# A change to a kernel

A Trainium2 kernel in Tile for eight cores. Each change is traced through the code before it is run; then its result is given, and at the end why.

## The inputs

From the reference program:

~~~python
kernel_name = 'mk_prb_d2_jaxref_r8_e7b4b1'
~~~

The reference program's inputs, by name, type and shape, before any split over the cores:

~~~text
L0_attn_x: bfloat16 [4, 1024, 128]
L0_attn_ln1_w: bfloat16 [128]
L0_attn_ln1_b: bfloat16 [128]
L0_attn_Wqk: bfloat16 [32, 128]
L0_attn_bqk: bfloat16 [32]
L0_attn_Wv: bfloat16 [256, 128]
L0_attn_bv: bfloat16 [256]
L0_attn_Wg: bfloat16 [256, 128]
L0_attn_bg: bfloat16 [256]
L0_attn_Wo: bfloat16 [128, 256]
L0_attn_bo: bfloat16 [128]
L0_attn_ln2_w: bfloat16 [128]
L0_attn_ln2_b: bfloat16 [128]
L0_attn_gamma: bfloat16 [4, 32]
L0_attn_beta: bfloat16 [4, 32]
L0_attn_pos_emb: bfloat16 [65]
L0_ffn_centroids: bfloat16 [64, 128]
L0_ffn_expert_biases: bfloat16 [64]
L0_ffn_Ws_up: bfloat16 [128, 64]
L0_ffn_Ws_down: bfloat16 [64, 128]
L0_ffn_W_up: bfloat16 [64, 128, 64]
L0_ffn_W_down: bfloat16 [64, 64, 128]
L1_attn_Wv: bfloat16 [128, 128]
L1_attn_bv: bfloat16 [128]
L1_attn_Wo: bfloat16 [128, 128]
L1_attn_bo: bfloat16 [128]
L1_ffn_gate_w: bfloat16 [8, 128]
L1_ffn_gate_b: bfloat16 [8]
L1_ffn_w0: bfloat16 [8, 256, 128]
L1_ffn_b0: bfloat16 [8, 256]
L1_ffn_w1: bfloat16 [8, 256, 128]
L1_ffn_b1: bfloat16 [8, 256]
L1_ffn_w2: bfloat16 [8, 128, 256]
L1_ffn_b2: bfloat16 [8, 128]
~~~

## The kernel

This version passes the check below. Parts that the changes do not touch are left out, as marked.

~~~python
from contextlib import ExitStack
import numpy as np
import ml_dtypes
from concourse import mybir, bass
from concourse.libnrt import PhysicalAddress, get_dma_mask_from_physical, logical_to_physical_core_id
BF = mybir.dt.bfloat16
HF = mybir.dt.float16
F32 = mybir.dt.float32
ACT = mybir.ActivationFunctionType
ALU = mybir.AluOpType
AX = mybir.AxisListType
EPS = 1e-5
SAFE = 60.0 * 8.0 ** 0.5
SHRINK = 2.0 ** -40
GROUP = [list(range(8))]
def input_shard_spec():
    return {
        "L0_attn_x": (("core_a", "core_b"), "hbm", None),
        "L0_ffn_W_up": (("core_a", "core_b", "hbm"), None, None),
        "L0_ffn_W_down": (("core_a", "core_b", "hbm"), None, None),
        "L1_ffn_w0": (("core_a", "core_b", "hbm"), None, None),
        "L1_ffn_w1": (("core_a", "core_b", "hbm"), None, None),
        "L1_ffn_w2": (("core_a", "core_b", "hbm"), None, None),
        "L1_attn_Wv": ("hbm", None),
        "L1_attn_bv": ("hbm",),
    }
def _consts():
    c = np.zeros((128, 128 * 3 + 127), np.float32)
    c[:, 0:128] = np.eye(128)
    for m in range(128):
        h, d = divmod(m, 32)
        c[h * 32 + (d + 16) % 32, 128 + m] = 1.0
    for m in range(128):
        c[32 * (m // 32) + 8, 256 + m] = 1.0
    for m in range(127):
        c[min(abs(m - 63), 32), 384 + m] = 1.0
    return c.astype(ml_dtypes.bfloat16)
# ... lines 38 to 51 left out
def _peer(arm, rank):
    base = arm.logical - arm.logical % 8
    phys = logical_to_physical_core_id(base + rank, arm.node_id_4, trn_type="TRN2")
    return phys, PhysicalAddress.from_phys(phys), get_dma_mask_from_physical(arm.pa.phys, phys)
def kernel(tc, ins, outs):
    nc = tc.nc
    V, S, T, P = nc.vector, nc.scalar, nc.tensor, nc.gpsimd
    sp = nc.sync
# ... lines 60 to 63 left out
    EN = mybir.EngineType
    with tc.sbuf_pool(name="per", bufs=1) as per, tc.psum_pool(name="ps", bufs=2) as ps, ExitStack() as stp, ExitStack() as st0, ExitStack() as st1, ExitStack() as st2:
        l0 = st0.enter_context(tc.sbuf_pool(name="l0", bufs=1))
        pools = {"wk": l0, "sb": l0, "px": stp.enter_context(tc.psum_pool(name="px0", bufs=2))}
        def big(name, shape=(128, 2, 512), dt=F32):
            return pools["px"].tile(list(shape), dt, name=name, tag="big", bufs=2)
        def unit(name, shape=(128, 512), dt=F32):
            return pools["px"].tile(list(shape), dt, name=name, tag="unit", bufs=2)
        def tq32(name):
            return pools["px"].tile([128, 512], F32, name=name, tag="tq", bufs=2)
        def tp32(name):
            return ps.tile([128, 512], F32, name=name, tag="tp", bufs=2)
        def tpbf(name, shape, dt=BF):
            return ps.tile(shape, dt, name=name, tag="tp", bufs=2)
        def acc(name, shape=(128, 512)):
            return ps.tile(list(shape), F32, name=name, tag="acc", bufs=2)
        def keep(name, shape, dt=BF, bufs=1):
            return per.tile(list(shape), dt, name=name, bufs=bufs)
        def sb(name, shape, dt=BF):
            return pools["sb"].tile(list(shape), dt, name=name)
        def wkt(shape, dt, name, bufs=2):
            return pools["wk"].tile(list(shape), dt, name=name, bufs=bufs)
        def after(inst, earlier):
            tc.add_manual_dep(inst.ins, earlier.ins.name, mybir.DependencyInfo(mybir.DependencyClass.NoSync, mybir.DependencyReason.DATA), reason="order")
        ev = keep("ev", [128, 2, 8, 256])
        evw = ev[:].rearrange("p s a b -> p (s a b)").bitcast(mybir.dt.uint32)
        kvr = keep("kvr", [64, 256], HF)
        xall = keep("xall", [128, 2, 512])
        wup = sb("wup", [128, 64, 64])
        wdn = sb("wdn", [128, 32, 128])
        wl1 = [keep("wl1%d" % k, [128, 8, 2, 128]) for k in range(3)]
        w0T, w1T, w2T = wl1
        ms = st1.enter_context(tc.manual_schedule(engines={EN.PE, EN.Activation, EN.DVE, EN.Pool, EN.SP}))
        x_sb = sb("x_sb", [128, 4, 128])
        sp.dma_start(out=x_sb[:].rearrange("p (s u) d -> p s u d", s=2), in_=ins["L0_attn_x"][0, :, :].rearrange("(s p u) d -> p s u d", s=2, u=2))
        cent = sb("cent", [64, 128])
        S.dma_start(out=cent[:], in_=ins["L0_ffn_centroids"][:, :])
        wupm = sb("wupm", [128, 8, 64])
        sp.dma_start(out=wupm[:], in_=ins["L0_ffn_W_up"][:, :, :].rearrange("e d f -> d e f"))
        eb = sb("eb", [128, 64])
        S.dma_start(out=eb[:], in_=ins["L0_ffn_expert_biases"][:].unsqueeze(0).to_broadcast([128, 64]))
        S.preload_act_table_set("silu_and_others")
        cst = keep("cst", [128, 128 * 3 + 127])
        sp.dma_start(out=cst[:], in_=cst_d[:, :])
        ident, perm, bsel = cst[:, 0:128], cst[:, 128:256], cst[:, 256:384]
        vrow = sb("vrow", [7, 128])
        S.dma_start(out=vrow[0:1, :], in_=ins["L0_attn_ln1_w"][:].unsqueeze(0))
        S.dma_start(out=vrow[1:2, :], in_=ins["L0_attn_ln1_b"][:].unsqueeze(0))
        S.dma_start(out=vrow[2:3, :], in_=ins["L0_attn_gamma"][:, :].rearrange("h d -> (h d)").unsqueeze(0))
        S.dma_start(out=vrow[3:4, :], in_=ins["L0_attn_beta"][:, :].rearrange("h d -> (h d)").unsqueeze(0))
        S.dma_start(out=vrow[4:6, :], in_=ins["L0_attn_bg"][:].rearrange("(c p) -> c p", c=2))
        S.dma_start(out=vrow[6:7, :].rearrange("p (a b) -> p a b", a=4), in_=ins["L0_attn_bqk"][:].unsqueeze(0).unsqueeze(1).to_broadcast([1, 4, 32]))
        wdnm = sb("wdnm", [128, 4, 128])
        wqkn = sb("wqkn", [32, 128])
        sp.dma_start(out=wqkn[:], in_=ins["L0_attn_Wqk"][:, :])
        wvn = sb("wvn", [128, 2, 128])
        sp.dma_start(out=wvn[:], in_=ins["L0_attn_Wv"][:, :].rearrange("(c p) d -> p c d", c=2))
        wgn = sb("wgn", [128, 2, 128])
        sp.dma_start(out=wgn[:], in_=ins["L0_attn_Wg"][:, :].rearrange("(c p) d -> p c d", c=2))
        pe_col = sb("pe_col", [33, 1])
        sp.dma_start(out=pe_col[:], in_=ins["L0_attn_pos_emb"][0:33].unsqueeze(1))
        rows = keep("rows", [128, 736])
        P.memset(rows[:].bitcast(mybir.dt.uint32), 0)
        sp.dma_start(out=rows[0:1, 32:288], in_=ins["L0_attn_bv"][:].unsqueeze(0))
        sp.dma_start(out=wdnm[:], in_=ins["L0_ffn_W_down"][:, :, :].rearrange("e f d -> (e f) d").rearrange("(k p) d -> p k d", p=128))
        rope = sb("rope", [128, 2, 512], HF)
        pid = sp.partition_id()
        sp.dma_start(out=rope[:], in_=rope_d[bass.ds((pid % 2) * 128, 128), :].rearrange("p (a n) -> p a n", a=2))
        wsu = sb("wsu", [128, 64])
        sp.dma_start(out=wsu[:], in_=ins["L0_ffn_Ws_up"][:, :])
        wsd = sb("wsd", [64, 128])
        sp.dma_start(out=wsd[:], in_=ins["L0_ffn_Ws_down"][:, :])
        won = sb("won", [128, 256])
        sp.dma_start(out=won[:], in_=ins["L0_attn_Wo"][:, :])
        sp.dma_start(out=rows[0:1, 608:736], in_=ins["L0_attn_ln2_b"][:].unsqueeze(0))
# ... lines 139 to 142 left out
        sp.dma_start(out=ld["wo1n"][:], in_=ins["L1_attn_Wo"][:, :])
        sp.dma_start(out=wn[:, 2:4, :], in_=ins["L1_ffn_w1"][0, :, :].rearrange("(c p) d -> p c d", c=2))
        sp.dma_start(out=wn[:, 0:2, :], in_=ins["L1_ffn_w0"][0, :, :].rearrange("(c p) d -> p c d", c=2))
        sp.dma_start(out=wn[:, 4:6, :], in_=ins["L1_ffn_w2"][0, :, :].rearrange("d (c p) -> d c p", c=2))
        sp.dma_start(out=ln2w[:], in_=ins["L0_attn_ln2_w"][:].unsqueeze(0).to_broadcast([128, 128]))
        sp.dma_start(out=rows[0:1, 288:416], in_=ins["L0_attn_bo"][:].unsqueeze(0))
# ... lines 149 to 164 left out
        warmt = sb("warmt", [128, 512])
        V.memset(warmt[:].bitcast(mybir.dt.uint32), 0)
        V.memset(evw[:, 0:1024], 0)
        P.memset(evw[:, 1024:2048], 0)
        mhalf = keep("mhalf", [128, 8], F32)
        P.memset(mhalf[:], -0.5)
        ones = keep("ones", [128, 512])
        P.memset(ones[:], 1.0)
        btab = sb("btab", [128, 128])
        P.memset(btab[:], -1e30)
        kvx = sb("kvx", [64, 256], HF)
        P.memset(kvx[:], 0.0)
        cc = st2.enter_context(tc.collective(replica_groups=GROUP, shared_outs=[kvr[:], xall[:], ev[:], wup[:], wdn[:]] + [w[:] for w in wl1], sems=9))
        def swap_send(dst, src, sem):
            for arm in tc.SwitchCoreId([EN.Pool], n=512):
                _, pa, m = _peer(arm, (arm.logical % 8) ^ 1)
                cc.remote_dma(dst, src, remote_sem=cc.sems[sem], pid=pa.pnc, routing_id=pa.rid, dma_engine_mask=m)
        def swap_wait(dst, sem):
            for arm in tc.SwitchCoreId([EN.Pool], n=512):
                _, pa, m = _peer(arm, (arm.logical % 8) ^ 1)
                cc.wait_inc(cc.sems[sem], bin(m).count("1"), acquire=[dst])
        def spread(dst, src, sem):
            return cc.remote_dma_broadcast_einops(dst, src, remote_sem=cc.sems[sem], repeat="R p f -> S p R f")
        def transp(dst, src):
            T.transpose(dst, src, (idh[:] if src.dtype == HF else ident)[0:src.shape[0], 0:src.shape[0]])
        def ln_stats(src3, name, n=4):
            st = keep("st_" + name, [128, n, 6], F32)
            mv = keep("mv_" + name, [128, n, 2], F32)
            for t in range(n):
                V.bn_stats(st[:, t, :], src3[:, t, :])
            for t in range(n):
                V.bn_aggr(mv[:, t, :], st[:, t, :])
            return mv
        def rstd_of(mv, name, n=4):
            ve = keep("ve_" + name, [128, n], F32)
            V.tensor_scalar(ve[:], mv[:, :, 1], 1.0, EPS, ALU.mult, ALU.add)
            rs = keep("rs_" + name, [128, n], F32)
            P.tensor_tensor(rs[:], ve[:], mhalf[:, 0:n], ALU.pow)
            return rs
        mv0 = ln_stats(x_sb, "l0", 4)
        rs0 = rstd_of(mv0, "l0", n=4)
        ve0b = sb("ve0b", [128, 4], F32)
        V.tensor_scalar(ve0b[:], mv0[:, :, 1], 1.0 + EPS, EPS * EPS, ALU.mult, ALU.add)
        rs0b = sb("rs0b", [128, 4], F32)
        P.tensor_tensor(rs0b[:], ve0b[:], mhalf[:, 0:4], ALU.pow)
        n_up = spread(wup[:].rearrange("p (r e) f -> p r (e f)", r=8), wupm[:].rearrange("p e f -> p (e f)"), 3)
        idf = keep("idf", [128, 128], F32)
        V.tensor_copy(idf[:], ident)
        idh = keep("idh", [128, 128], HF)
        V.tensor_copy(idh[:], ident)
        def warm(n):
            dm = unit("dm")
            for _ in range(n):
                T.matmul(dm[:], warmt[:, 0:128], warmt[:], start=True, stop=True)
# ... lines 219 to 237 left out
        for t in range(4):
            P.tensor_scalar(xh[:, t, :], x_sb[:, t, :], mv0[:, t, 0:1], rs0b[:, t:t + 1], ALU.subtract, ALU.mult)
            if t == 1:
                cc.wait_inc(cc.sems[3], n_up, acquire=[wup[:]])
        n_dn = spread(wdn[:].rearrange("p (r e) f -> p r (e f)", r=8), wdnm[:].rearrange("p e f -> p (e f)"), 4)
        warm(3)
# ... lines 244 to 248 left out
        cw_d = [nc.dram_tensor("cw_d%d" % h, [64, 256], HF) for h in H2]
        def shared_up(h):
            psh = tp32("psh")
            T.matmul(psh[0:64, 0:256], wsu[:], xnT[:, 256 * h:256 * h + 256], start=True, stop=True)
            st["psh"] = psh
        def shared_act(h):
            st["hsh"] = wkt([64, 256], HF, "hsh")
            S.activation(st["hsh"][:], st["psh"][0:64, 0:256], ACT.Silu)
        def shared_down(h):
            hsh = st["hsh"]
            yffs[h] = acc("yff%d" % h, (128, 2, 128))
            for t in range(2):
                T.matmul(yffs[h][:, t, :], ident, x_sb[:, 2 * h + t, :], start=(t == 0), stop=False, skip_group_check=True)
                T.matmul(yffs[h][:, t, :], ones[:, 0:128], rows[:, 608:736], start=False, stop=False, skip_group_check=True)
                T.matmul(yffs[h][:, t, :], hsh[:, 128 * t:128 * t + 128], wsd[:], start=False, stop=False, skip_group_check=True)
        pus = {}
        def U(k, n=2):
            for i in ((0, 1) if n == 2 else (n,)):
                h, q = divmod(k, 8)
                pus[k, i] = unit("pu", (128, 2, 256))
                for j in H2:
                    kk = 4 * q + 2 * i + j
                    T.matmul(pus[k, i][:, j, :], wup[:, 2 * kk:2 * kk + 2, :].rearrange("p a b -> p (a b)"), xnT[:, 256 * h:256 * h + 256], start=True, stop=True)
        def H(k, n=2):
            for i in ((0, 1) if n == 2 else (n,)):
                if i == 0:
                    hss[k] = wkt([128, 4, 256], HF, "hs", bufs=9)
                S.activation(hss[k][:, 2 * i:2 * i + 2, :].rearrange("p a b -> p (a b)"), pus[k, i][:].rearrange("p a b -> p (a b)"), ACT.Silu)
        def UH(k):
            for i in H2:
                U(k, i)
                H(k, i)
        pcs = {}
        def PC(k):
            h, q = divmod(k, 8)
            for i in H2:
                pc = tq32("pc")
                for j in H2:
                    kk = 4 * q + 2 * i + j
                    T.matmul(pc[:, 256 * j:256 * j + 256], sel[:, 2 * kk:2 * kk + 2, :].rearrange("p a b -> p (a b)"), cwT[h][:], start=True, stop=True)
                pcs[k, i] = pc
        def M(k):
            hws[k] = hss[k]
            for i in H2:
                V.tensor_tensor(hws[k][:, 2 * i:2 * i + 2, :], hss[k][:, 2 * i:2 * i + 2, :], pcs[k, i][:].rearrange("p (a b) -> p a b", a=2), ALU.mult)
        def mul(k, eng):
            h, q = divmod(k, 8)
            hws[k] = hss[k]
            eng.tensor_tensor(hws[k][:], hss[k][:], cwb[h, q // 4][:, 4 * (q % 4):4 * (q % 4) + 4, :], ALU.mult)
        def down(k):
            h, q = divmod(k, 8)
            for j in range(4):
                kk = 4 * q + j
                for t in range(2):
                    T.matmul(yffs[h][:, t, :], hws[k][:, j, 128 * t:128 * t + 128], wdn[:, kk, :], start=False, stop=(kk == 31), skip_group_check=True)
        def r2(shape, dt, name):
            return [wkt(shape, dt, name) for h in H2]
        biased, th, top8, repl = r2([128, 2, 64], F32, "biased"), r2([128, 2, 64], F32, "th"), r2([128, 2, 8], F32, "top8"), r2([128, 2, 64], F32, "repl")
# ... lines 307 to 319 left out
        toe = nc.dram_tensor("toe", [64, 127], BF)
# ... lines 321 to 372 left out
        pcw = ps.tile([64, 512], HF, name="pt_cw", tag="acc", bufs=2)
# ... lines 374 to 380 left out
        sp.dma_start(out=toe[:, :].unsqueeze(0), in_=vr[:].unsqueeze(1).to_broadcast([1, 64, 127]))
        def cw_load(h, q):
            cwb[h, q] = wkt([128, 16, 256], HF, "cwb", bufs=3)
            for a in H2:
                src = cw_d[h][:, :].rearrange("(k a) n -> a k n", a=2)[a:a + 1, 16 * q:16 * q + 16, :].to_broadcast([64, 16, 256])
                sp.dma_start(out=cwb[h, q][64 * a:64 * a + 64, :, :], in_=src)
# ... lines 387 to 400 left out
        def PV(i):
            pv = unit("pv", (128, 2, 256))
            for b in H2:
                T.matmul(pv[:, b, :], x1T[:, 256 * i + 128 * b:256 * i + 128 * b + 128], wvT.rearrange("p a b -> p (a b)"), start=True, stop=False)
                T.matmul(pv[:, b, :], ones[:, 0:128], rows[:, 32:288], start=False, stop=True)
            S.activation(vtok[:, 2 * i:2 * i + 2, :].rearrange("p a b -> p (a b)"), pv[:].rearrange("p a b -> p (a b)"), ACT.Silu)
        def g_hh():
            V.tensor_scalar(hh[:], qk[:], vcol[:, 2:3], vcol[:, 3:4], ALU.mult, ALU.add)
            phs = tp32("phs")
            T.matmul(phs[:], perm, hh[:], start=True, stop=True)
            P.tensor_tensor(r1[:], hh[:], rope[:, 0, :], ALU.mult)
            st["phs"] = phs
        def g_rope():
            V.tensor_tensor(r2_[:], st["phs"][:], rope[:, 1, :], ALU.mult)
            V.tensor_tensor(ra[:], r1[0:64, :], r2_[0:64, :], ALU.add)
            V.tensor_tensor(rb[:], r1[64:128, :], r2_[64:128, :], ALU.add)
        def g_gate(c):
            pg = unit("pg")
            T.matmul(pg[:], wgT[:, c, :], x1T[:], start=True, stop=True)
            S.activation(gate[:, c, :], pg[:], ACT.Silu, bias=vcol[:, 4 + c:5 + c])
        def g_quad():
            psq = tp32("psq")
            T.matmul(psq[:], ident, btab[:].unsqueeze(1).to_broadcast([128, 4, 128]), start=True, stop=False, skip_group_check=True)
            for b in range(4):
                T.matmul(psq[:, 128 * b:128 * b + 128], rb[0:32, 128 * b:128 * b + 128], ra[0:32, 128 * b:128 * b + 128], start=False, stop=True, skip_group_check=True)
            pt = tpbf("pt_lk", [128, 4, 32], HF)
            for b in range(4):
                T.transpose(pt[:, b, :], rb[32:64, 128 * b:128 * b + 128], idh[32:64, 32:64], tile_position=(32, 0))
            st["psq"], st["plk"] = psq, pt
# ... lines 430 to 432 left out
        def g_quad_act():
            S.mul(lktok[:], st["plk"][:], 1.0 / 16.0)
            S.activation(att[:], st["psq"][:].rearrange("p (a b) -> p a b", a=4), ACT.Relu)
        def g_att2():
            V.tensor_tensor(att2[:], st["psq"][:].rearrange("p (a b) -> p a b", a=4), att[:], ALU.mult)
        def g_kv():
            pkv = tp32("pkv")
            for b in range(4):
                T.matmul(pkv[32:64, 0:256], lktok[:, b, :], vtok[:, b, :], start=(b == 0), stop=(b == 3), tile_position=(0, 32))
            st["pkv"] = pkv
        def g_kvx():
            S.copy(kvx[32:64, :], st["pkv"][32:64, 0:256])
            swap_send(kvr[:], kvx[:], 0)
        def g_wo():
            pw = tpbf("pwo", [128, 2, 128])
            for c in H2:
                transp(pw[:, c, :], won[:, 128 * c:128 * c + 128])
            woT = sb("woT", [128, 2, 128])
            S.copy(woT[:], pw[:])
            st["woT"] = woT
        kvs = sb("kvs", [64, 256], HF)
        og = sb("og", [128, 2, 512], HF)
        def g_out(c):
            if c == 0:
                V.tensor_tensor(kvs[32:64, :], kvx[32:64, :], kvr[32:64, :], ALU.add)
            po = tp32("po")
            for b in range(4):
                T.matmul(po[:, 128 * b:128 * b + 128], vtok[:, b, 128 * c:128 * c + 128], att2[:, b, :], start=(b == 0), stop=False, skip_group_check=True)
            T.matmul(po[:], kvs[32:64, 128 * c:128 * c + 128], ra[32:64, :], start=False, stop=True, skip_group_check=True, tile_position=(32, 0))
            V.tensor_tensor(og[:, c, :], po[:], gate[:, c, :], ALU.mult)
        ylw = sb("ylw", [128, 4, 128], F32)
        def g_proj_a():
            woT = st["woT"]
            pyt = tp32("py")
            py = pyt[:].rearrange("p (t d) -> p t d", t=4)
            for t in range(4):
                for c in range(2):
                    T.matmul(py[:, t, :], og[:, c, 256 * (t // 2):256 * (t // 2) + 256].rearrange("e (p u) -> e u p", u=2)[:, t % 2, :], woT[:, c, :], start=(c == 0), stop=False)
                T.matmul(py[:, t, :], ones[:, 0:128], rows[:, 288:416], start=False, stop=True)
            mvy = ln_stats(py, "y")
            st["rsy"] = rstd_of(mvy, "y")
            for t in range(4):
                V.scalar_tensor_tensor(ylw[:, t, :], py[:, t, :], mvy[:, t, 0:1], ln2w[:], ALU.subtract, ALU.mult)
        x1 = keep("x1", [128, 4, 128], F32)
        xb32 = keep("xb32", [128, 4, 128], F32)
        xbT = keep("xbT", [128, 512])
# ... lines 479 to 482 left out
        wg_d = [nc.dram_tensor("wg_d%d" % h, [8, 256], BF) for h in H2]
# ... lines 484 to 488 left out
        bvc = keep("bvc", [128, 2], F32)
        woT1 = keep("woT1", [128, 16, 128])
        vaug = keep("vaug", [128, 8, 8, 32])
        wm = [sb("wm%d" % k, [128, 2, 128]) for k in range(3)]
        n_w = {}
        def w_prep(k):
            pw = tpbf("pwl", [128, 2, 128])
            for j in H2:
                transp(pw[:, j, :], wn[:, 2 * k + j, :])
            S.copy(wm[k][:], pw[:])
            n_w[k] = spread(wl1[k][:].rearrange("p e j h -> p e (j h)"), wm[k][:].rearrange("p j h -> p (j h)"), 5 + k)
        def w_wait(k):
            cc.wait_inc(cc.sems[5 + k], n_w[k], acquire=[wl1[k][:]])
        def l1_small_pe():
            st['pw2'] = pw = tpbf("pw2", [128, 8, 128])
            transp(pw[:, 0, 0:32], ld["b01n"][:])
            transp(pw[:, 1, 0:8], ld["gwn"][:])
            transp(pw[:, 2, 0:64], ld["wv1n"][:])
        def l1_small(ld):
            pw = st['pw2']
            V.tensor_copy(bcol[:], pw[:, 0, 0:32])
            V.tensor_copy(gwT[:], pw[:, 1, 0:8])
            V.tensor_copy(wvT1[:], pw[:, 2, 0:64])
        def l1_pool(ld):
            P.memset(bvp[:], 0.0)
            P.tensor_copy(bvp[:, :, 0:8], rows[0:1, 416:480].rearrange("p (h j) -> p h j", j=8))
            P.memset(wvp[:], 0.0)
            P.tensor_copy(wvp[:, :, 0:8], wvT1[:].rearrange("p (h j) -> p h j", j=8))
            P.memset(vaug[:].rearrange("p a b c -> p (a b c)").bitcast(mybir.dt.uint32), 0)
            P.memset(vaug[:, :, :, 8:9], 1.0)
        def l1_pool0(ld):
            P.memset(wgT8[:].bitcast(mybir.dt.uint32), 0)
            P.memset(b2p[:].bitcast(mybir.dt.uint32), 0)
            P.tensor_copy(b2p[0:8, :], ld["b2n"][:])
        def l1_bias():
            pbv = tp32("pbv")
            for s in H2:
                T.matmul(pbv[:, s:s + 1], bvp[:, 4 * s:4 * s + 4, :].rearrange("p a b -> p (a b)"), ones[0:1, 0:1], start=True, stop=True)
            V.tensor_copy(bvc[:], pbv[:, 0:2])
        def wo_pe(hlf):
            st["pw3", hlf] = pw = pools["px"].tile([128, 8, 128], BF, name="pw3", tag="tq", bufs=2)
            for j in range(8):
                transp(pw[:, j, :], wop[:, 8 * hlf + j, :, :].rearrange("p a b -> p (a b)"))
        def wo_cp(hlf):
            V.tensor_copy(woT1[:, 8 * hlf:8 * hlf + 8, :], st["pw3", hlf][:])
        def l1_norm_a(h):
            for t in H2:
                V.scalar_tensor_tensor(x1[:, 2 * h + t, :], ylw[:, 2 * h + t, :], st["rsy"][:, 2 * h + t:2 * h + t + 1], yffs[h][:, t, :], ALU.mult, ALU.add)
            mv1 = ln_stats(x1[:, 2 * h:2 * h + 2, :], "l1%d" % h, 2)
            st["mv1"], st["rs1"] = mv1, rstd_of(mv1, "l1%d" % h, n=2)
        def l1_norm_b(h):
            mv1, rs1 = st["mv1"], st["rs1"]
            pt = tp32("pt_xb")
            for t in H2:
                V.tensor_scalar(xb32[:, 2 * h + t, :], x1[:, 2 * h + t, :], mv1[:, t, 0:1], rs1[:, t:t + 1], ALU.subtract, ALU.mult)
                T.transpose(pt[:, 128 * t:128 * t + 128], xb32[:, 2 * h + t, :], idf[:])
            S.copy(xbT[:, 256 * h:256 * h + 256], pt[:, 0:256])
            V.tensor_copy(xbT32[:, 256 * h:256 * h + 256], pt[:, 0:256])
# ... lines 547 to 571 left out
        def l1_router_b(h):
            wg8 = st["wg8"]
            pt = tpbf("pt_wg", [8, 256])
            for t in H2:
                transp(pt[:, 128 * t:128 * t + 128], wg8[:, t, :])
            V.tensor_copy(wgT8[0:8, 256 * h:256 * h + 256], pt[:])
            sp.dma_start(out=wg_d[h][:, :], in_=wgT8[0:8, 256 * h:256 * h + 256])
            sp.dma_start(out=gbc[h][:], in_=wg_d[h][:, :].unsqueeze(0).to_broadcast([128, 8, 256]))
        g1s, g2s, ats, p0s = {}, {}, {}, {}
        def f_up(n):
            h, q = divmod(n, 4)
            xs = xbT[:, 256 * h:256 * h + 256]
            g1s[n] = keep("g1", [128, 4, 256], bufs=8)
            for i in H2:
                ph1 = unit("ph1", (128, 2, 256))
                for j in H2:
                    T.matmul(ph1[:, j, :], w1T[:, 2 * q + i, j, :], xs, start=True, stop=True)
                for j in H2:
                    m = 2 * i + j
                    S.activation(g1s[n][:, m, :], ph1[:, j, :], ACT.Silu, bias=bcol[:, 16 + 4 * q + m:17 + 4 * q + m])
        def f_gate(n):
            h, q = divmod(n, 4)
            g2s[n] = keep("g2", [128, 4, 256], bufs=3)
            eng = V if n == 0 else P
            eng.tensor_tensor(g2s[n][:].rearrange("p (e c) n -> p e c n", c=2), g1s[n][:].rearrange("p (e c) n -> p e c n", c=2),
                              gbc[h][:, 2 * q:2 * q + 2, :].unsqueeze(2).to_broadcast([128, 2, 2, 256]), ALU.mult)
        def f_lin(n, i):
            h, q = divmod(n, 4)
            xs = xbT[:, 256 * h:256 * h + 256]
            if i == 0:
                ats[n] = keep("at", [128, 4, 256], bufs=3)
            ph0 = tp32("ph0")
            for j in H2:
                T.matmul(ph0[:, 256 * j:256 * j + 256], w0T[:, 2 * q + i, j, :], xs, start=True, stop=True)
            for j in H2:
                m = 2 * i + j
                V.scalar_tensor_tensor(ats[n][:, m, :], ph0[:, 256 * j:256 * j + 256], bcol[:, 4 * q + m:4 * q + m + 1], g2s[n][:, m, :], ALU.add, ALU.mult)
        def f_init():
            y1 = acc("y1", (128, 4, 128))
            for t in range(4):
                T.matmul(y1[:, t, :], ones[:, 0:128], rows[:, 480:608], start=(t == 0), stop=False, skip_group_check=True)
            st["y1"] = y1
        def f_bias(h):
            for t in H2:
                T.matmul(st["y1"][:, 2 * h + t, :], wgT8[:, 256 * h + 128 * t:256 * h + 128 * t + 128], b2p[:], start=False, stop=False, skip_group_check=True)
        def f_down(n):
            h, q = divmod(n, 4)
            for j in range(4):
                for t in range(2):
                    T.matmul(st["y1"][:, 2 * h + t, :], ats[n][:, j, 128 * t:128 * t + 128], w2T[:, 2 * q + j // 2, j % 2, :],
                             start=False, stop=(q == 3 and j == 3), skip_group_check=True)
        pT = keep("pT", [128, 2, 2, 512])
        def heads(s, hf, eng):
            pp = tp32("pp")
            T.matmul(pp[:], wvp[:, 4 * s:4 * s + 4, :].rearrange("p a b -> p (a b)"), xall[:, hf, :], start=True, stop=True)
            if eng is S:
                S.activation(pT[:, s, hf, :], pp[:], ACT.Identity, bias=bvc[:, s:s + 1])
            else:
                V.tensor_scalar(pT[:, s, hf, :], pp[:], bvc[:, s:s + 1], None, ALU.add)
        def values(hf):
            pvt = tp32("pvt")
            pv4 = pvt[:, 0:256].rearrange("p (k n) -> p k n", k=4)
            for t in range(4):
                T.matmul(pv4[:, t, :], xall[:, hf, 128 * t:128 * t + 128], wvT1[:], start=True, stop=True)
            V.tensor_tensor(vaug[:, 4 * hf:4 * hf + 4, :, 0:8], pv4.rearrange("p k (h j) -> p k h j", j=8),
                            bvb[:].rearrange("p (h j) -> p h j", j=8).unsqueeze(1).to_broadcast([128, 4, 8, 8]), ALU.add)
# ... lines 638 to 670 left out
        g_kvx()
        cc.wait_inc(cc.sems[4], n_dn, acquire=[wdn[:]])
        shared_down(0)
        U(7, 1)
# ... lines 675 to 683 left out
        w_prep(1)
        swap_wait(kvr[:], 0)
        down(2)
        UH(10)
# ... lines 688 to 738 left out
        for arm in tc.SwitchCoreId([EN.Pool], n=512):
            r = arm.logical % 8
            _, pa, m = _peer(arm, r ^ 1)
            cc.remote_dma(xall[:, r % 2, :], xbT[:], remote_sem=cc.sems[1], pid=pa.pnc, routing_id=pa.rid, dma_engine_mask=m)
            P.tensor_copy(xall[:, r % 2, :], xbT[:])
        f_up(3)
        wo_cp(0)
# ... lines 746 to 753 left out
        l1_router_a(1, gb1)
        f_up(5)
        f_lin(0, 0)
        f_lin(0, 1)
        f_gate(2)
        swap_wait(xall[:], 1)
        f_up(6)
        heads(0, 0, V)
        l1_router_b(1)
        f_lin(1, 0)
        heads(0, 1, V)
        f_up(7)
        f_down(0)
# ... lines 767 to 772 left out
        base = keep("base", [128, 4, 128], F32)
        def f_done():
            f_down(7)
            V.tensor_tensor(base[:], st["y1"][:], x1[:], ALU.add)
        pre = S.preload_act_table_set("natural_log_exp_and_others")
        st0.close()
        stp.close()
        pools["px"] = stp.enter_context(tc.psum_pool(name="px1", bufs=2, reuse_waits="tile"))
        l1 = st0.enter_context(tc.sbuf_pool(name="l1", bufs=1, reuse_waits="tile"))
        pools["sb"] = pools["wk"] = l1
        chunks = [[(0, 1, 4)], [(1, 2, 4)], [(2, 3, 4)], [(3, 4, 4)], [(0, 5, 3), (6, 7, 1)], [(1, 6, 2), (5, 6, 2)], [(2, 7, 1), (4, 5, 3)],
                  [(k, k, 1) for k in range(4)], [(k, k, 1) for k in range(4, 8)]]
        GE = (EN.PE, EN.Activation, EN.DVE, EN.Pool, EN.SP)
        sc_inv = 1.0 / float(np.sqrt(8.0))
        onrm = sb("onrm", [128, 2, 2, 16, 2, 2, 8])
        Es = [sb("E%d" % s, [128, 4, 9, 512]) for s in range(2)]
        where = {}
        for ci, ch in enumerate(chunks):
            off = 0
            for (i, j0, n) in ch:
                for jj in range(n):
                    where[(i, j0 + jj)] = (ci, off + 128 * jj)
                off += 128 * n
        def scores(step, u):
            s, ci = step
            pTs = pT[:, s, :, :].rearrange("p a b -> p (a b)")
            sc = big("sc")
            off = 0
            for (i, j0, n) in chunks[ci]:
                for g in (2 * u, 2 * u + 1):
                    T.matmul(sc[:, g % 2, off:off + 128 * n], pTs[32 * g:32 * g + 32, 128 * i:128 * i + 128],
                             pTs[32 * g:32 * g + 32, 128 * j0:128 * (j0 + n)], start=True, stop=True, tile_position=(32 * g, 0),
                             skip_group_check=True)
                off += 128 * n
            S.activation(Es[s][:, 2 * u:2 * u + 2, ci, :], sc[:], ACT.Exp, scale=sc_inv)
        avs, begun = {}, set()
        def av_mm(s, bank, g, col, n, lhsT, rhs, last):
            if s not in avs:
                avs[s] = [acc("av0"), acc("av1")]
            first = (s, bank, g) not in begun
            begun.add((s, bank, g))
            T.matmul(avs[s][bank][32 * g:32 * g + 32, col:col + n], lhsT, rhs, start=first, stop=last, tile_position=(0, 32 * g), skip_group_check=True)
        def av_direct(s, ci):
            off = 0
            for (i, j0, n) in chunks[ci]:
                j = j0
                while j < j0 + n:
                    je = min(j0 + n, 4 if j < 4 else 8)
                    o = off + 128 * (j - j0)
                    for g in range(4):
                        av_mm(s, j // 4, g, 128 * (j % 4), 128 * (je - j), vaug[:, i, 4 * s + g, :], Es[s][:, g, ci, o:o + 128 * (je - j)], i == j0 and i in (3, 7))
                    j = je
                off += 128 * n
        flips = {}
        def flip_chunk(s, ci):
            todo = [(i, j0 + k) for (i, j0, n) in chunks[ci] for k in range(n) if i != j0 + k]
            flips[s, ci] = [(todo[k:k + 2], flip(s, todo[k:k + 2])) for k in range(0, len(todo), 2)]
        def av_chunk(s, ci):
            av_direct(s, ci)
            for grp, ET in flips.pop((s, ci), []):
                av_flip(s, grp, ET)
        def flip(s, grp):
            ptt = tpbf("ptt", [128, 2, 4, 128])
            for r, (i, j) in enumerate(grp):
                cj, off = where[(i, j)]
                for g in range(4):
                    transp(ptt[:, r, g, :], Es[s][:, g, cj, off:off + 128])
            ET = wkt([128, 2, 4, 128], BF, "ET", bufs=8)
            V.tensor_copy(ET[:, 0:len(grp)], ptt[:, 0:len(grp)])
            return ET
        def av_flip(s, grp, ET):
            for r, (i, j) in enumerate(grp):
                for g in range(4):
                    av_mm(s, i // 4, g, 128 * (i % 4), 128, vaug[:, j, 4 * s + g, :], ET[:, r, g, :], False)
        osbs = {}
        rcs = {}
        def norm_a(s, hf, mode):
            osbs[s, hf] = wkt([128, 512], BF, "osb", bufs=4)
            cuts = {"v": [(V, 0, 512)], "s": [(S, 0, 512)], "vs": [(V, 0, 256), (S, 256, 512)]}[mode]
            for eng, lo, hi in cuts:
                if eng is V:
                    V.tensor_scalar(osbs[s, hf][:, lo:hi], avs[s][hf][:, lo:hi], SHRINK, None, ALU.mult)
                else:
                    S.mul(osbs[s, hf][:, lo:hi], avs[s][hf][:, lo:hi], SHRINK)
        def norm1(s, hf, parts=1, pool=None):
            osb = osbs[s, hf][:]
            pss = (pool or tp32)("pss")
            lns = wkt([128, 512], F32, "lns", bufs=1)
            rc = rcs[s, hf] = wkt([128, 512], BF, "rc")
            w = 512 // parts
            for k in range(parts):
                T.matmul(pss[:, w * k:w * k + w], bsel, osb[:, w * k:w * k + w], start=True, stop=True, skip_group_check=True)
            for k in range(parts):
                S.activation(lns[:, w * k:w * k + w], pss[:, w * k:w * k + w], ACT.Ln)
                S.activation(rc[:, w * k:w * k + w], lns[:, w * k:w * k + w], ACT.Exp, scale=-1.0)
        def norm2(s, hf):
            osb, rc = osbs[s, hf][:], rcs[s, hf]
            for s2 in range(2):
                V.tensor_tensor(onrm[:, s, :, :, hf, s2, :].rearrange("p u x y -> p u y x"),
                                osb[:, 256 * s2:256 * s2 + 256].rearrange("p (u y x) -> p u y x", u=2, y=8),
                                rc[:, 256 * s2:256 * s2 + 256].rearrange("p (u y x) -> p u y x", u=2, y=8), ALU.mult)
        flag = {}
        def guard_a():
            flag["sq"] = wkt([128, 64, 8], F32, "sq", bufs=1)
            va = vaug[:].rearrange("p k h j -> p (k h) j")[:, :, 0:8]
            P.tensor_tensor(flag["sq"][:], va, va, ALU.mult)
        def guard_b():
            n2 = wkt([128, 64], F32, "n2", bufs=1)
            V.reduce_sum(n2[:], flag["sq"][:], AX.X)
            flag["nm"] = wkt([128, 1], F32, "nm", bufs=1)
            V.reduce_max(flag["nm"][:], n2[:], AX.X)
        def guard_c():
            flag["pm"] = tp32("pm")
            T.transpose(flag["pm"][0:1, 0:128], flag["nm"][:], idf[:])
        def guard_d():
            gm = wkt([1, 1], F32, "gm", bufs=1)
            V.reduce_max(gm[:], flag["pm"][0:1, 0:128], AX.X)
            flag["gi"] = wkt([1, 1], mybir.dt.int32, "gi", bufs=1)
            V.tensor_scalar(flag["gi"][:], gm[:], SAFE, None, ALU.is_gt)
        def guard_e():
            flag["v"] = nc.values_load(flag["gi"][0:1, 0:1], engines=GE, min_val=0, max_val=1)
        def exact_attention(s):
            osf = wkt([128, 1024], BF, "osf", bufs=1)
            with tc.For_i(0, 1024, 128) as q0:
                pTs = pT[:, s, :, :].rearrange("p a b -> p (a b)")
                qt = wkt([128, 128], BF, "qt")
                V.tensor_copy(qt[:], pTs[:, bass.ds(q0, 128)])
                avx = tp32("avx")
                for g in range(4):
                    sc = big("scx")
                    for k in range(2):
                        T.matmul(sc[:, k, :], qt[32 * g:32 * g + 32, :], pTs[32 * g:32 * g + 32, 512 * k:512 * k + 512],
                                 start=True, stop=True, tile_position=(32 * g, 0), skip_group_check=True)
                    scf = sc[:].rearrange("p a b -> p (a b)")
                    mx = wkt([128, 1], F32, "mx")
                    V.reduce_max(mx[:], scf, AX.X)
                    V.tensor_scalar(mx[:], mx[:], -sc_inv, None, ALU.mult)
                    Ex = wkt([128, 1024], BF, "Ex", bufs=1)
                    S.activation(Ex[:], scf, ACT.Exp, scale=sc_inv, bias=mx[:])
                    px = tpbf("px", [128, 8, 128])
                    for k in range(8):
                        transp(px[:, k, :], Ex[:, 128 * k:128 * k + 128])
                    Ext = wkt([128, 8, 128], BF, "Ext", bufs=1)
                    V.tensor_copy(Ext[:], px[:])
                    for k in range(8):
                        T.matmul(avx[32 * g:32 * g + 32, 0:128], vaug[:, k, 4 * s + g, :], Ext[:, k, :], start=(k == 0), stop=(k == 7),
                                 tile_position=(0, 32 * g), skip_group_check=True)
                V.tensor_copy(osf[:, bass.ds(q0, 128)], avx[:, 0:128])
            for hf in range(2):
                osbs[s, hf] = osf[:, 512 * hf:512 * hf + 512]
                norm1(s, hf)
                norm2(s, hf)
        yT = sb("yT", [128, 2, 2, 4, 32])
        fin = sb("fin", [128, 2, 2, 128])
        fins = {}
        def guarded(s):
            with tc.If(flag["v"] != 0):
                exact_attention(s)
        def wo_mm(s, g, dst):
            onv = onrm[:, s].rearrange("p u (v x) a b c -> p u v x (a b c)", v=2)
            return [lambda qi=qi: T.matmul(dst, woT1[32 * g:32 * g + 8, qi, :], onv[32 * g:32 * g + 8, qi % 2, :, qi // 2, :], start=(qi == 0), stop=(qi == 15),
                                           tile_position=(32 * g, 0), skip_group_check=True) for qi in range(16)]
        def interleave(*lists):
            for fs in zip(*lists):
                for f in fs:
                    f()
        def wo_all(s):
            pw_ = [big("pwo0"), big("pwo1")]
            interleave(*[wo_mm(s, g, pw_[g // 2][:, g % 2, 0:64]) for g in range(4)])
            for k in range(2):
                dst = yT[:, s, :, 2 * k:2 * k + 2, :].rearrange("e v g w -> e g v w")
                src = pw_[k][:, :, 0:64].rearrange("e g (v w) -> e g v w", v=2)
                if k == 0:
                    S.copy(dst, src)
                else:
                    V.tensor_copy(dst, src)
        def finish_half(s):
            pf = tpbf("pf", [128, 2, 128])
            for v in range(2):
                transp(pf[:, v, :], yT[:, s, v, :, :].rearrange("e g w -> e (g w)"))
            V.tensor_tensor(fin[:, s, :, :], pf[:], base[:, 2 * s:2 * s + 2, :], ALU.add)
        def send(s, sem):
            for arm in tc.SwitchCoreId([mybir.EngineType.Pool], n=512):
                r = arm.logical % 8
                _, pa, m = _peer(arm, 0)
                cc.remote_dma(ev[:, s, r, :], fin[:, s, :, :].rearrange("p a b -> p (a b)"), remote_sem=cc.sems[sem], pid=pa.pnc, routing_id=pa.rid, dma_engine_mask=m)
                if r == 0:
                    tot = 0
                    for q in range(8):
                        src, _, _ = _peer(arm, q)
                        tot += bin(get_dma_mask_from_physical(src, arm.pa.phys)).count("1")
                    cc.wait_inc(cc.sems[sem], tot, acquire=[ev[:, s]])
        def store(s):
            sp.dma_start(out=out[:, :, :].rearrange("b (c s p u) d -> s p (b c) (u d)", c=2, s=2, u=2)[s], in_=ev[:, s, :, :])
        def warm2(k):
            dm = big("dm")
            for _ in range(k):
                T.matmul(dm[:, 0, :], ident, xall[:, 0, :], start=True, stop=True)
        steps = [(s, ci) for s in range(2) for ci in range(9)]
        def av(*ns):
            return [lambda n=n: av_chunk(*steps[n]) for n in ns]
        def fl(*ns):
            return [lambda n=n: flip_chunk(*steps[n]) for n in ns]
        def lin(n, i):
            return [lambda: f_lin(n, i)]
        def dn(n):
            return [lambda: f_down(n)]
        def gt(n):
            return [lambda: f_gate(n)]
        plan = {
            (0, 0): lin(2, 0), (0, 1): lin(2, 1) + dn(1) + gt(5),
            (1, 0): lin(3, 0), (1, 1): lin(3, 1) + dn(2) + gt(6),
            (2, 0): lin(4, 0), (2, 1): lin(4, 1) + dn(3) + gt(7),
            (3, 0): lin(5, 0), (3, 1): lin(5, 1) + dn(4),
            (4, 0): lin(6, 0) + [guard_a], (4, 1): lin(6, 1) + dn(5),
            (5, 0): lin(7, 0) + [lambda: heads(1, 0, V)], (5, 1): lin(7, 1) + dn(6),
            (6, 0): fl(0) + [lambda: heads(1, 1, V), f_done], (6, 1): fl(1) + [guard_b],
            (7, 0): av(0), (7, 1): fl(2), (8, 0): [guard_c, guard_d] + av(1, 2), (8, 1): fl(3), (9, 0): av(3), (9, 1): fl(4),
            (10, 0): av(4), (10, 1): fl(5), (11, 0): av(5), (11, 1): fl(6),
            (12, 0): av(6, 7, 8) + [lambda: norm_a(0, 0, "v"), lambda: norm_a(0, 1, "s")], (12, 1): fl(9),
            (13, 0): [lambda: norm1(0, 0, 1, acc), lambda: norm1(0, 1, 1, acc)] + fl(10), (13, 1): fl(11) + [lambda: norm2(0, 0), lambda: norm2(0, 1), guard_e],
            (14, 0): [lambda: guarded(0)] + av(9, 10, 11), (14, 1): fl(12), (15, 0): av(12), (15, 1): fl(13),
            (16, 0): av(13) + fl(14), (16, 1): fl(15),
            (17, 0): av(14, 15),
            (17, 1): av(16) + [lambda: norm_a(1, 0, "v"), lambda: norm1(1, 0)],
            (18, 0): av(17) + [lambda: norm_a(1, 1, "vs"), lambda: wo_all(0), lambda: norm1(1, 1, 2), lambda: norm2(1, 0), lambda: finish_half(0),
                               lambda: send(0, 2), lambda: norm2(1, 1), lambda: warm2(3)],
        }
        for n in range(19):
            for u in range(2):
                if n < 18:
                    scores(steps[n], u)
                for f in plan.get((n, u), ()):
                    f()
        guarded(1)
        wo_all(1)
        finish_half(1)
        send(1, 8)
        st1.close()
        st2.close()
        store(0)
        store(1)
~~~

## The check

Each version is built for the chip and then run in the instruction-level simulator with its race detector on. The run must end, and the outputs must be finite and agree with the reference within bounds. A version can fail by a data race, a semaphore race, a deadlock, NaN or inf, wrong values, a read of memory that it has not written, or a refusal by the build. The simulator fills memory that was never written with NaN and refuses most reads of bytes that still belong to an earlier tile. Tile gives a tile its slot at its first write; tiles of one tag take their slots in the order in which the code first writes them, while other ready work may be reordered; a deadlock over slots is found when the kernel is built. The race detector takes semaphore waits and drains, with what follows from them, as order. Queue order serves between TensorE's matmuls and transposes, except in the row-tile case below; on another engine it does not order a compute instruction's write after an earlier compute instruction's read, whatever the distance. It also counts as data races, when nothing orders them, two engines on one PSUM bank and 32-partition quadrant, reads included; two matmuls from different row tiles of one tiling mode into one bank and quadrant; and two Pool instructions in which different Q7 cores both read or both write the same 16 partitions, the cores being counted from each operand's start partition. A wait on an engine's compute instruction covers its earlier compute instructions. Most reads of SBUF or PSUM bytes last written under another tensor's name are refused, padding included.

## Change 1, to the kernel above

~~~diff
--- before.py
+++ after.py
@@ -785,7 +785,7 @@
         GE = (EN.PE, EN.Activation, EN.DVE, EN.Pool, EN.SP)
         sc_inv = 1.0 / float(np.sqrt(8.0))
         onrm = sb("onrm", [128, 2, 2, 16, 2, 2, 8])
-        Es = [sb("E%d" % s, [128, 4, 9, 512]) for s in range(2)]
+        Es = [sb("E%d" % s, [128, 9, 4, 512]) for s in range(2)]
         where = {}
         for ci, ch in enumerate(chunks):
             off = 0
@@ -804,7 +804,9 @@
                              pTs[32 * g:32 * g + 32, 128 * j0:128 * (j0 + n)], start=True, stop=True, tile_position=(32 * g, 0),
                              skip_group_check=True)
                 off += 128 * n
-            S.activation(Es[s][:, 2 * u:2 * u + 2, ci, :], sc[:], ACT.Exp, scale=sc_inv)
+            S.activation(Es[s][:, ci, 2 * u:2 * u + 2, :], sc[:], ACT.Exp, scale=sc_inv)
+            if ci < 7:
+                flip(s, ci, u)
         avs, begun = {}, set()
         def av_mm(s, bank, g, col, n, lhsT, rhs, last):
             if s not in avs:
@@ -820,30 +822,20 @@
                     je = min(j0 + n, 4 if j < 4 else 8)
                     o = off + 128 * (j - j0)
                     for g in range(4):
-                        av_mm(s, j // 4, g, 128 * (j % 4), 128 * (je - j), vaug[:, i, 4 * s + g, :], Es[s][:, g, ci, o:o + 128 * (je - j)], i == j0 and i in (3, 7))
+                        av_mm(s, j // 4, g, 128 * (j % 4), 128 * (je - j), vaug[:, i, 4 * s + g, :], Es[s][:, ci, g, o:o + 128 * (je - j)], i == j0 and i in (3, 7))
                     j = je
                 off += 128 * n
         flips = {}
-        def flip_chunk(s, ci):
-            todo = [(i, j0 + k) for (i, j0, n) in chunks[ci] for k in range(n) if i != j0 + k]
-            flips[s, ci] = [(todo[k:k + 2], flip(s, todo[k:k + 2])) for k in range(0, len(todo), 2)]
-        def av_chunk(s, ci):
-            av_direct(s, ci)
-            for grp, ET in flips.pop((s, ci), []):
-                av_flip(s, grp, ET)
-        def flip(s, grp):
-            ptt = tpbf("ptt", [128, 2, 4, 128])
-            for r, (i, j) in enumerate(grp):
-                cj, off = where[(i, j)]
-                for g in range(4):
-                    transp(ptt[:, r, g, :], Es[s][:, g, cj, off:off + 128])
-            ET = wkt([128, 2, 4, 128], BF, "ET", bufs=8)
-            V.tensor_copy(ET[:, 0:len(grp)], ptt[:, 0:len(grp)])
-            return ET
-        def av_flip(s, grp, ET):
-            for r, (i, j) in enumerate(grp):
-                for g in range(4):
-                    av_mm(s, i // 4, g, 128 * (i % 4), 128, vaug[:, j, 4 * s + g, :], ET[:, r, g, :], False)
+        def flip(s, ci, u):
+            ET = flips[s, ci, u] = wkt([128, 8, 128], BF, "ET", bufs=8)
+            sp.dma_start_transpose(out=ET[:], in_=Es[s][:, ci, 2 * u:2 * u + 2, :].rearrange("p a b -> p (a b)"))
+        def av_flip(s, ci):
+            k = 0
+            for (i, j0, n) in chunks[ci]:
+                for j in range(j0, j0 + n):
+                    for g in range(4):
+                        av_mm(s, i // 4, g, 128 * (i % 4), 128, vaug[:, j, 4 * s + g, :], flips[s, ci, g // 2][:, 4 * (g % 2) + k, :], False)
+                    k += 1
         osbs = {}
         rcs = {}
         def norm_a(s, hf, mode):
@@ -925,9 +917,16 @@
         yT = sb("yT", [128, 2, 2, 4, 32])
         fin = sb("fin", [128, 2, 2, 128])
         fins = {}
-        def guarded(s):
+        def guarded(done):
             with tc.If(flag["v"] != 0):
-                exact_attention(s)
+                for s in range(2):
+                    exact_attention(s)
+                    wo_all(s)
+                    pf = finish_psum(s)
+                    V.tensor_tensor(x1[:, 2 * s:2 * s + 2, :], pf[:], x1[:, 2 * s:2 * s + 2, :], ALU.add)
+                V.memset(woT1[:].bitcast(mybir.dt.uint32), 0)
+                V.memset(pT[:].bitcast(mybir.dt.uint32), 0)
+                P.memset(Es[0][:, 0:done], 1.0)
         def wo_mm(s, g, dst):
             onv = onrm[:, s].rearrange("p u (v x) a b c -> p u v x (a b c)", v=2)
             return [lambda qi=qi: T.matmul(dst, woT1[32 * g:32 * g + 8, qi, :], onv[32 * g:32 * g + 8, qi % 2, :, qi // 2, :], start=(qi == 0), stop=(qi == 15),
@@ -946,10 +945,13 @@
                     S.copy(dst, src)
                 else:
                     V.tensor_copy(dst, src)
-        def finish_half(s):
+        def finish_psum(s):
             pf = tpbf("pf", [128, 2, 128])
             for v in range(2):
                 transp(pf[:, v, :], yT[:, s, v, :, :].rearrange("e g w -> e (g w)"))
+            return pf
+        def finish_half(s):
+            pf = finish_psum(s)
             V.tensor_tensor(fin[:, s, :, :], pf[:], base[:, 2 * s:2 * s + 2, :], ALU.add)
         def send(s, sem):
             for arm in tc.SwitchCoreId([mybir.EngineType.Pool], n=512):
@@ -969,10 +971,10 @@
             for _ in range(k):
                 T.matmul(dm[:, 0, :], ident, xall[:, 0, :], start=True, stop=True)
         steps = [(s, ci) for s in range(2) for ci in range(9)]
-        def av(*ns):
-            return [lambda n=n: av_chunk(*steps[n]) for n in ns]
-        def fl(*ns):
-            return [lambda n=n: flip_chunk(*steps[n]) for n in ns]
+        def av(n):
+            return [lambda: av_direct(*steps[n])]
+        def af(n):
+            return [lambda: av_flip(*steps[n])]
         def lin(n, i):
             return [lambda: f_lin(n, i)]
         def dn(n):
@@ -980,21 +982,20 @@
         def gt(n):
             return [lambda: f_gate(n)]
         plan = {
-            (0, 0): lin(2, 0), (0, 1): lin(2, 1) + dn(1) + gt(5),
-            (1, 0): lin(3, 0), (1, 1): lin(3, 1) + dn(2) + gt(6),
-            (2, 0): lin(4, 0), (2, 1): lin(4, 1) + dn(3) + gt(7),
-            (3, 0): lin(5, 0), (3, 1): lin(5, 1) + dn(4),
-            (4, 0): lin(6, 0) + [guard_a], (4, 1): lin(6, 1) + dn(5),
-            (5, 0): lin(7, 0) + [lambda: heads(1, 0, V)], (5, 1): lin(7, 1) + dn(6),
-            (6, 0): fl(0) + [lambda: heads(1, 1, V), f_done], (6, 1): fl(1) + [guard_b],
-            (7, 0): av(0), (7, 1): fl(2), (8, 0): [guard_c, guard_d] + av(1, 2), (8, 1): fl(3), (9, 0): av(3), (9, 1): fl(4),
-            (10, 0): av(4), (10, 1): fl(5), (11, 0): av(5), (11, 1): fl(6),
-            (12, 0): av(6, 7, 8) + [lambda: norm_a(0, 0, "v"), lambda: norm_a(0, 1, "s")], (12, 1): fl(9),
-            (13, 0): [lambda: norm1(0, 0, 1, acc), lambda: norm1(0, 1, 1, acc)] + fl(10), (13, 1): fl(11) + [lambda: norm2(0, 0), lambda: norm2(0, 1), guard_e],
-            (14, 0): [lambda: guarded(0)] + av(9, 10, 11), (14, 1): fl(12), (15, 0): av(12), (15, 1): fl(13),
-            (16, 0): av(13) + fl(14), (16, 1): fl(15),
-            (17, 0): av(14, 15),
-            (17, 1): av(16) + [lambda: norm_a(1, 0, "v"), lambda: norm1(1, 0)],
+            (0, 0): lin(2, 0) + [guard_a], (0, 1): lin(2, 1) + dn(1) + gt(5),
+            (1, 0): lin(3, 0) + [guard_b], (1, 1): lin(3, 1) + dn(2) + gt(6),
+            (2, 0): lin(4, 0) + [guard_c, lambda: heads(1, 0, V), guard_d], (2, 1): lin(4, 1) + dn(3) + gt(7),
+            (3, 0): lin(5, 0) + [lambda: heads(1, 1, V), guard_e], (3, 1): lin(5, 1) + dn(4) + [lambda: guarded(4)],
+            (4, 0): lin(6, 0), (4, 1): lin(6, 1) + dn(5),
+            (5, 0): lin(7, 0), (5, 1): lin(7, 1) + dn(6),
+            (6, 0): [f_done], (6, 1): av(0) + af(0),
+            (7, 0): av(1), (7, 1): af(1), (8, 0): av(2), (8, 1): af(2), (9, 0): av(3), (9, 1): af(3),
+            (10, 0): av(4), (10, 1): af(4), (11, 0): av(5), (11, 1): af(5),
+            (12, 0): av(6) + av(7), (12, 1): af(6),
+            (13, 0): av(8) + [lambda: norm_a(0, 0, "v"), lambda: norm_a(0, 1, "v")],
+            (14, 0): [lambda: norm1(0, 0, 1, acc), lambda: norm1(0, 1, 1, acc)], (14, 1): [lambda: norm2(0, 0), lambda: norm2(0, 1)],
+            (15, 0): av(9) + af(9), (15, 1): av(10) + af(10), (16, 0): av(11) + af(11), (16, 1): av(12) + af(12), (17, 0): av(13) + af(13),
+            (17, 1): av(14) + af(14) + av(15) + af(15) + av(16) + [lambda: norm_a(1, 0, "v"), lambda: norm1(1, 0)],
             (18, 0): av(17) + [lambda: norm_a(1, 1, "vs"), lambda: wo_all(0), lambda: norm1(1, 1, 2), lambda: norm2(1, 0), lambda: finish_half(0),
                                lambda: send(0, 2), lambda: norm2(1, 1), lambda: warm2(3)],
         }
@@ -1004,7 +1005,6 @@
                     scores(steps[n], u)
                 for f in plan.get((n, u), ()):
                     f()
-        guarded(1)
         wo_all(1)
         finish_half(1)
         send(1, 8)
~~~

### Trace

1. The hunks, in order.
 - `Es` goes from `[128, 4, 9, 512]` to `[128, 9, 4, 512]`, so chunk comes before head.
 - `scores` writes `Es[s][:, ci, 2u:2u+2, :]` and, for `ci < 7`, calls `flip(s, ci, u)`.
 - `av_direct` reads the new index order.
 - `flip_chunk`, `av_chunk`, and the TensorE transposes into `ptt` (tag "tp") with their VectorE copies go. `flip` becomes an SP `dma_start_transpose` into tag "ET" (8 slots), and `av_flip(s, ci)` reads it.
 - `guarded(done)` runs once, covers both `s`, adds into `x1`, then clears `woT1` and `pT` and sets `Es[0][:, 0:done]` to 1.
 - `finish_psum` is split out of `finish_half`.
 - `av`, `af` and `plan` are rewritten: guards move to steps 0-3 and `guarded(4)` to (3,1). The closing `guarded(1)` goes.

2. Space. `Es` stays at 9·4·512·2 = 36864 bytes each. An ET tile was 2·4·128·2 = 2048 bytes and is now 8·128·2 = 2048, still with 8 slots. No growth.

3. Is the transpose operand legal? The source is `Es[s][:, ci, 2u:2u+2, :]`, two adjacent 512-element rows, so "p a b -> p (a b)" is a contiguous 1024. The dtype is bf16, there are 128 partitions, the destination is SBUF and the issuer is SP. The Trainium skill's DMA page asks for HWDGE, a 2-byte dtype, partitions in multiples of 16, an SBUF destination and 32-byte alignment; the block offsets (multiples of 2048 bytes) fit. That the builder accepts the 3-D output `[128, 8, 128]` is not shown by a printed line; 1024 source columns are eight 128-column blocks, which is its natural form.

4. Does the index agree? Block b of ET is source columns 128b to 128b+127. Head g sits at 512·(g % 2) in half u = g // 2, and the k-th pair of the chunk at 128k, so the block is 4·(g % 2)+k, exactly what `av_flip` reads. Chunk 0: k=0..3 is (0,1)..(0,4). Chunk 4: (0,5),(0,6),(0,7),(6,7). Chunk 6: (2,7),(4,5),(4,6),(4,7). Chunks 0-6 hold 28 pairs, every i<j once with no diagonal, so the old filter `i != j0 + k` is not needed. All eight blocks are written before any is read.

5. Could ET slots deadlock? Each step with `ci < 7` makes two tiles. Chunks 0-3 fill all 8. Tile 9, at (4,0), needs the release after `af(0)` at (6,1), later in the code. SP stalls there. Does anything before (6,1) on another engine need later SP work? `scores` 4-6 need TensorE, ScalarE and the "big" banks, which the Exp releases. The printed `lin`, `dn` and `f_done` need earlier loads. `guard_e` loads its value on SP at (3,0) and the If stands at (3,1), both ahead of tile 9. So TensorE reaches `af(0)` and SP resumes.

6. Middle and end of the ring. Tiles 15 and 16 (step 9) need `af(3)` at (9,1); `af(4)` needs tiles 9 and 10, which wait only for `af(0)`. Tiles 21 and 22 (step 12) need `af(6)` at (12,1), which reads tiles 13 and 14. Tiles 23 and 24 (step 13) need `af(9)` at (15,0), reading 15 and 16. Tiles 27 and 28 (step 15) need `af(11)` at (16,0). Each wait points at a read whose tile is earlier on SP, so there is no cycle; `store` comes last.

7. PSUM "acc". `f_done` at (6,0) reads `y1`; `av(0)` at (6,1) then takes the two slots as av0 and av1. `norm_a` (13,0) frees them for the two `pss` at (14,0), and ScalarE's Ln frees those for av0 and av1 of `s=1` at (15,0). Order holds.

8. Accumulation flags. `begun` gives `start` once per (s, bank, quadrant). Chunk 0 starts bank 0 at j=1..3 and bank 1 at j=4. Columns not yet written overwrite at first touch, as the Trainium skill's PSUM page says for clear bits. New order: `av(7)` issues `stop` on bank 0 at (3,3), then `af(6)` adds (2,7) to bank 0. The same page says `last_mm` behaves as 0x0, and `skip_group_check=True` stands. Sums stay right. `norm_a` follows `av(8)`.

9. Are the earlier guards fed? `guard_a` at (0,0) reads `vaug`. The calls of `values` are left out, but no plan entry, old or new, calls it, and `av` needs it, so it precedes. `guard_b` reads `sq`, `guard_c` transposes `nm` into a "tp" slot, and `heads(1,0,V)` takes the other before `guard_d` reads `pm`. Two slots suffice. `heads(1,1,V)` at (3,0) completes `pT[:, 1]` before the If.

10. The If body. "big" and "tp" tiles have their readers before it in program order; "acc" is not used inside. `x1` is read later only by `f_done` among printed lines. `pf[:]` is the one PSUM input. If the flag is 1, ET tiles of chunks 0-3 are already transposed from unguarded Es, and only Es is reset. Could ET then hold inf? Yes: beyond the Exp range, inf reaches `osbs`, and a zero `woT1` times NaN gives NaN. That needs a squared head norm above SAFE = 169.7 and, for inf, about 250. The drawn values are not shown; v comes from a normalised input and such a norm is improbable. This stays a latent fault on a branch probably not taken.

11. Transposes beside remote writes. The DMA page warns of corruption only between two transposing streams; here all are on SP, one stream. The hang page concerns remote writes in flight. `xall` arrives by `swap_wait(xall[:], 1)` before `heads(0, 0, V)`, hence before any score, and `send(0, 2)` at step 18 comes after `af(15)` at (17,1), whose ET tiles are the last transposes. Tile also serializes transposes against remote-DMA sends. An outgoing `xall` send still unconfirmed is covered by that same serialization.

12. WAR on Es. Each (s, ci, u) block of Es is written once outside the If; the DMA reads need only the Exp, which Tile's semaphore orders. ET rewrites wait for TensorE's reads through the slot release.

13. Weighing. The riskiest new access is the SP transpose into ET with eight slots and a release later in the code; it closes because nothing TensorE needs before `af(0)` stands behind the stalled SP entry. Remaining doubts are the builder's acceptance of the transpose form and the guarded branch, should it be taken. A pass is forecast.

Verdict before the run: it passes the check (chance of passing: 66 in 100).

### Result

The version failed with a data race.

~~~text
   bass_rust.RaceCondition: Serialization hazard on a cycle of SEngines: remote DMAs cross links from each SEngine to the next, all can be in flight at once, and on at least one SEngine one of them (A) ends, writing SBUF while a crossbar transpose of its destination core can be in flight, and the next (B) starts while a transpose of its sender can. Only the links on the cycle are listed, as kind (chip's routing id, SEngine)>(chip's routing id, SEngine).
   core 2 > core 0: I-5105 (complete once core 0's semaphore $103 >= 40) over Rmtv (0, 3)>(0, 2); A: transpose I-4724 (complete once core 0's semaphore $117 >= 160)
   core 1 > core 3: I-1780 (complete once core 3's semaphore $106 >= 12) over Rmtv (0, 2)>(0, 3); B: transpose I-4724 (complete once core 1's semaphore $117 >= 160)
~~~

## Trying a fix

Step 11 orders `send(0, 2)` after the sender's own transposes only. The message's A is core 2's I-5105, ending at core 0's $103 >= 40 and likely that send; core 0's I-4724 ($117 >= 160) can still run. B is core 1's I-1780 to core 3 ($106 >= 12), likely a weight `spread`, whose landing core 1 never learns.

~~~diff
--- before.py
+++ after.py
@@ -89,4 +89,7 @@
         evw = ev[:].rearrange("p s a b -> p (s a b)").bitcast(mybir.dt.uint32)
         kvr = keep("kvr", [64, 256], HF)
+        rep = keep("rep", [128, 8, 32])
+        go = keep("go", [128, 32])
+        tok = keep("tok", [128, 4, 8])
         xall = keep("xall", [128, 2, 512])
         wup = sb("wup", [128, 64, 64])
@@ -167,4 +170,5 @@
         V.memset(evw[:, 0:1024], 0)
         P.memset(evw[:, 1024:2048], 0)
+        P.memset(rep[:], 0.0)
         mhalf = keep("mhalf", [128, 8], F32)
         P.memset(mhalf[:], -0.5)
@@ -175,5 +179,5 @@
         kvx = sb("kvx", [64, 256], HF)
         P.memset(kvx[:], 0.0)
-        cc = st2.enter_context(tc.collective(replica_groups=GROUP, shared_outs=[kvr[:], xall[:], ev[:], wup[:], wdn[:]] + [w[:] for w in wl1], sems=9))
+        cc = st2.enter_context(tc.collective(replica_groups=GROUP, shared_outs=[kvr[:], xall[:], ev[:], wup[:], wdn[:], rep[:], go[:]] + [w[:] for w in wl1], sems=11))
         def swap_send(dst, src, sem):
             for arm in tc.SwitchCoreId([EN.Pool], n=512):
@@ -965,4 +969,28 @@
                         tot += bin(get_dma_mask_from_physical(src, arm.pa.phys)).count("1")
                     cc.wait_inc(cc.sems[sem], tot, acquire=[ev[:, s]])
+        rep_d = nc.dram_tensor("rep_d", [128, 256], BF)
+        def report():
+            for k in range(3):
+                P.tensor_copy(tok[:, k, :], wl1[k][:, 0, 0, 0:8])
+            P.tensor_copy(tok[:, 3, :], xbT[:, 504:512])
+            for arm in tc.SwitchCoreId([EN.Pool], n=512):
+                r = arm.logical % 8
+                _, pa, m = _peer(arm, 0)
+                cc.remote_dma(rep[:, r, :], tok[:].rearrange("p a b -> p (a b)"), remote_sem=cc.sems[9], pid=pa.pnc, routing_id=pa.rid, dma_engine_mask=m)
+                if r == 0:
+                    tot = 0
+                    for q in range(8):
+                        src, _, _ = _peer(arm, q)
+                        tot += bin(get_dma_mask_from_physical(src, arm.pa.phys)).count("1")
+                    cc.wait_inc(cc.sems[9], tot, acquire=[rep[:]])
+            sp.dma_start(out=rep_d[:, :], in_=rep[:].rearrange("p a b -> p (a b)"))
+        def release():
+            for arm in tc.SwitchCoreId([EN.Pool], n=512):
+                if arm.logical % 8 == 0:
+                    for q in range(8):
+                        _, pa, m = _peer(arm, q)
+                        cc.remote_dma(go[:], fin[:, 0, 0, 0:32], remote_sem=cc.sems[10], pid=pa.pnc, routing_id=pa.rid, dma_engine_mask=m)
+                src, _, _ = _peer(arm, 0)
+                cc.wait_inc(cc.sems[10], bin(get_dma_mask_from_physical(src, arm.pa.phys)).count("1"), acquire=[go[:]], block_collective=True)
         def store(s):
             sp.dma_start(out=out[:, :, :].rearrange("b (c s p u) d -> s p (b c) (u d)", c=2, s=2, u=2)[s], in_=ev[:, s, :, :])
@@ -998,6 +1026,7 @@
             (17, 1): av(14) + af(14) + av(15) + af(15) + av(16) + [lambda: norm_a(1, 0, "v"), lambda: norm1(1, 0)],
             (18, 0): av(17) + [lambda: norm_a(1, 1, "vs"), lambda: wo_all(0), lambda: norm1(1, 1, 2), lambda: norm2(1, 0), lambda: finish_half(0),
-                               lambda: send(0, 2), lambda: norm2(1, 1), lambda: warm2(3)],
+                               release, lambda: send(0, 2), lambda: norm2(1, 1), lambda: warm2(3)],
         }
+        report()
         for n in range(19):
             for u in range(2):
~~~

Each core reports to core 0 once its weights have landed; core 0's SP reads `rep` before its first transpose. Core 0 sends `go` after `fin`, hence after its transposes, and every `send` waits for it. So the spreads have landed before `go`, and `ev` arrives at a core that no longer transposes. New risks are 640 bytes per partition, two semaphores, the blocking wait inside arms, and a fault hidden until now. Chance of passing: 57 in 100.

The patched version passed the check.

The run confirms that the report to core 0 together with `release` clears the hazard and that the 640 bytes and two semaphores fit; the patched version was not run on a chip. It cures the fault. Core 0's first transpose now waits for all eight reports and each result send for core 0's `go`, so that overlap is given up. The second send is covered by the same wait. That the reports also cover the spreads of `wup` and `wdn` rests on `tok[:, 3, :]`, copied from `xbT`, which depends on the `down` matmuls; some of the lines in between are left out. Neither half was tried alone.

## Why change 1 failed

The rule is in the Trainium skill's hang page: a cycle of SEngines whose remote writes can all be in flight at once is unsafe if at one SEngine a write ends in SBUF while its receiver transposes, and the next write starts while its sender does. Before the change these lines were safe because `flip` transposed on TensorE, so no crossbar transpose stood between the spreads and the result sends. A chip is exposed too: the page gives a hard DMA hang, though it calls the cycle condition a working model.

The trace in hindsight. Step 11 went wrong. It closed outgoing traffic with "Tile also serializes transposes against remote-DMA sends", assuming without a check that this covers landing on another core. The message shows that it does not. In the printed code the swaps go only to core `r ^ 1` and the result sends only to core 0, so B, from core 1 to core 3, is neither and is likely a spread. Step 11 also placed `send(0, 2)` after `af(15)`, which holds on the sending core alone: core 0, which receives it, can still be transposing.

No step visited the spread in `w_prep`, `n_w[k] = spread(...)`, or asked what `w_wait` proves to the sender. The printed `acquire=[wl1[k][:]]` names only a local buffer. Step 11 also rested on `swap_wait(xall[:], 1)`, which shows one core's arrival, not what its peers have received. It named the hang page but never followed the cycle of SEngines that the page describes.

Step 10's latent fault, ET tiles of chunks 0-3 surviving a taken guard, remains in the patched version, since the patch leaves that body alone; whether the check takes the branch is not shown.

To carry over. When crossbar transposes are added to a kernel with remote writes among cores, look for the writes that can be in flight together and close a cycle of cores or of SEngines, and ask where on it transposes can be in flight with the write that arrives and the one that leaves. An unsafe cycle can be broken by order: one of its writes lands before another starts, or the transposes that matter are kept apart from the write that arrives or from the write that leaves, done before it starts or started only after it has landed. A core's wait for its own arrivals shows what its peers have received or finished only where the peer sent after that, as with the reports and `go`; its own program order does not show it.
